# A change to a kernel

A Trainium2 kernel in Tile. Each change is traced through the code before it is run; then its result is given, and at the end why.

## The inputs

From the reference program:

~~~python
kernel_name = 'mk_flamingo_gated_d2_seqx_r4_b9f3e1'
~~~

The reference program's inputs, by name, type and shape:

~~~text
x: float32 [32, 112, 256]
ctx_512: float32 [32, 375, 128]
g_xattn: float32 [2]
g_ffn: float32 [2]
L0_xattn_Wq: float32 [256, 256]
L0_xattn_bq: float32 [256]
L0_xattn_Wk: float32 [128, 256]
L0_xattn_bk: float32 [256]
L0_xattn_Wv: float32 [128, 256]
L0_xattn_bv: float32 [256]
L0_xattn_Wo: float32 [256, 256]
L0_xattn_bo: float32 [256]
L0_ffn_wf: float32 [256, 256]
L0_ffn_uf: float32 [256, 256]
L0_ffn_bf: float32 [256]
L0_ffn_wi: float32 [256, 256]
L0_ffn_ui: float32 [256, 256]
L0_ffn_bi: float32 [256]
L0_ffn_wc: float32 [256, 256]
L0_ffn_uc: float32 [256, 256]
L0_ffn_bc: float32 [256]
L0_ffn_wo: float32 [256, 256]
L0_ffn_uo: float32 [256, 256]
L0_ffn_bo: float32 [256]
L0_ffn_in_c: float32 [256]
L1_xattn_Wq: float32 [256, 1024]
L1_xattn_Wk: float32 [128, 1024]
L1_xattn_Wv: float32 [128, 1024]
L1_xattn_Wo: float32 [1024, 256]
L1_xattn_bo: float32 [256]
L1_ffn_centroids: float32 [64, 256]
L1_ffn_expert_biases: float32 [64]
L1_ffn_Ws_up: float32 [256, 128]
L1_ffn_Ws_down: float32 [128, 256]
L1_ffn_W_up: float32 [64, 256, 128]
L1_ffn_W_down: float32 [64, 128, 256]
~~~

## The kernel

This version passes the check below.

~~~python
from contextlib import ExitStack
import concourse.bass as bass
import concourse.tile as tile
from concourse import mybir
from concourse._compat import with_exitstack
from concourse.masks import make_identity
F32 = mybir.dt.float32
BF16 = mybir.dt.bfloat16
I32 = mybir.dt.int32
AF = mybir.ActivationFunctionType
ALU = mybir.AluOpType
AX = mybir.AxisListType
PSUM = bass.MemoryType.PSUM
DRAM = bass.MemoryType.DRAM
B, S, D = 32, 112, 256
LKV, DC = 375, 128
NH = 16
KC, NKC = 125, 3
G = 4
NG = B // G
GT = G * S
INNER = 1024
E, F, TOPK = 64, 128, 8
NT = B * S
NBLK = (NT * TOPK + 127 * E) // 128
NBLK += NBLK % 2
EW = 2 * F + D
P_SLOT, P_W, P_DST, PW = D, D + 8, D + 16, D + 24
NOWHERE = 1.0e6
EPS = 1e-5
REPLACED = -3.0e38
C_BQ, C_BK, C_BV, C_INC, C_BG = 0, 2, 4, 6, 8
R_BO0, R_BOF, R_BO1, R_EB, R_G = 0, 256, 512, 768, 832
NROW = 836
@with_exitstack
def flamingo_kernel(ctx: ExitStack, tc: tile.TileContext, a: dict, out: bass.AP):
    nc = tc.nc
    const = ctx.enter_context(tc.tile_pool(name="const", bufs=1))
    ident = const.tile([128, 128], F32, tag="ident", name="ident")
    make_identity(nc, ident)
    eps = const.tile([S, 1], F32, tag="eps", name="eps")
    nc.gpsimd.memset(eps, EPS)
    cols = const.tile([128, 14], F32, tag="cols", name="cols")
    nc.sync.dma_start(cols, a["cols"])
    rows = const.tile([S, NROW], F32, tag="rows", name="rows")
    nc.sync.dma_start(rows, a["rows"].partition_broadcast(S))
    tg = const.tile([S, 4], F32, tag="tg", name="tg")
    nc.scalar.activation(tg, rows[:, R_G : R_G + 4], AF.Tanh)
    stats = const.tile([S, B, 2], F32, tag="stats", name="stats")
    ones = const.tile([128, 128], F32, tag="ones", name="ones")
    nc.gpsimd.memset(ones, 1.0)
    ones16 = const.tile([S, S], BF16, tag="ones16", name="ones16")
    nc.gpsimd.memset(ones16, 1.0)
    earlier = const.tile([S, S], F32, tag="earlier", name="earlier")
    nc.gpsimd.affine_select(
        earlier, ones[:S, :S], [[1, S]], ALU.is_gt, 0.0, base=0, channel_multiplier=-1
    )
    earlier16 = const.tile([S, S], BF16, tag="earlier16", name="earlier16")
    nc.vector.tensor_copy(earlier16, earlier)
    e_row32 = const.tile([S, E], I32, tag="e_row32", name="e_row32")
    nc.gpsimd.iota(e_row32, [[NT, E]], base=1, channel_multiplier=0)
    e_row = const.tile([S, E], F32, tag="e_row", name="e_row")
    nc.vector.tensor_copy(e_row, e_row32)
    e_col32 = const.tile([128, 1], I32, tag="e_col32", name="e_col32")
    nc.gpsimd.iota(e_col32, [[0, 1]], base=0, channel_multiplier=1)
    e_col = const.tile([128, 1], F32, tag="e_col", name="e_col")
    nc.vector.tensor_copy(e_col, e_col32)
    place32 = const.tile([S, G, TOPK], I32, tag="place32", name="place32")
    nc.gpsimd.iota(place32, [[S * TOPK, G], [1, TOPK]], base=0, channel_multiplier=TOPK)
    place = const.tile([S, G, TOPK], F32, tag="place", name="place")
    nc.vector.tensor_copy(place, place32)
    seen = const.tile([S, G + 1, E], BF16, tag="seen", name="seen")
    nc.vector.memset(seen[:, G, :], 0.0)
    half = const.tile([S, G], F32, tag="half", name="half")
    nc.gpsimd.memset(half, -0.5)
    cent = const.tile([128, 2, E], F32, tag="cent", name="cent")
    nc.sync.dma_start(cent, a["centT"].rearrange("(c p) e -> p c e", p=128))
    dram = ctx.enter_context(tc.tile_pool(name="dram", bufs=1, space=DRAM))
    xrows = dram.tile([E * NT, PW], F32, tag="xrows", name="xrows")
    yrows = dram.tile([NT * TOPK, D], F32, tag="yrows", name="yrows")
    blank = const.tile([128, PW], F32, tag="blank", name="blank")
    nc.gpsimd.memset(blank, 0.0)
    nc.gpsimd.dma_start(
        xrows.rearrange("(e r) c -> r e c", e=E)[:128],
        blank.unsqueeze(1).to_broadcast([128, E, PW]),
    )
    def disjoint(group, ins):
        tc.declare_no_dep(ins.ins, group=group, reason="other rows")
        tc.add_to_no_dep_group(group, ins.ins)
    xs = [const.tile([S, G, D], F32, tag=f"x{g}", name=f"x{g}") for g in range(NG)]
    small = ctx.enter_context(tc.tile_pool(name="small", bufs=4))
    attention = ExitStack()
    work = attention.enter_context(tc.tile_pool(name="work", bufs=2))
    def row_stats(b):
        st = small.tile([S, 6], F32, tag="bn", name=f"bn_{b}")
        nc.vector.bn_stats(st, xs[b // G][:, b % G, :])
        nc.vector.bn_aggr(stats[:, b, :], st)
    def inverse_std(tag):
        sd = small.tile([S, B], F32, tag="sd", name=f"sd_{tag}", bufs=1)
        nc.scalar.activation(sd, stats[:, :, 1], AF.Sqrt, bias=eps)
        rstd = small.tile([S, B], F32, tag="rstd", name=f"rstd_{tag}", bufs=2)
        nc.vector.reciprocal(rstd, sd)
        return rstd
    def normed_T(g, rstd, dst, psum, tag, pool=None, ptag="mm"):
        xn = (pool or work).tile([S, G, D], F32, tag="xn", name=f"xn_{tag}_{g}")
        for j in range(G):
            b = g * G + j
            nc.vector.tensor_scalar(
                xn[:, j, :], xs[g][:, j, :], stats[:, b, 0:1], rstd[:, b : b + 1],
                ALU.subtract, ALU.mult,
            )
        for c in range(2):
            pt = psum.tile([128, GT], F32, tag=ptag, name=f"ptx_{tag}_{g}_{c}")
            for j in range(G):
                nc.tensor.transpose(
                    pt[:, j * S : (j + 1) * S], xn[:, j, c * 128 : (c + 1) * 128], ident[:S, :S]
                )
            nc.vector.tensor_copy(dst[:, c, :], pt)
    def add_gated(b, branch, gate):
        xb = xs[b // G][:, b % G, :]
        nc.vector.scalar_tensor_tensor(xb, branch, tg[:, gate : gate + 1], xb, ALU.mult, ALU.add)
        row_stats(b)
    def softmax_group(pools, tag, score):
        p = pools["p"].tile([S, G, LKV], F32, tag="p", name=f"p_{tag}")
        nmax = small.tile([S, 4], F32, tag="nmax", name=f"nmax_{tag}")
        tot = small.tile([S, 4], F32, tag="tot", name=f"tot_{tag}")
        for h in range(2):
            ps = pools["ps_s"].tile([S, 2, 512], F32, tag="s", name=f"ps_{tag}_{h}")
            for i in range(2):
                score(2 * h + i, ps[:, i, :LKV])
            nc.vector.tensor_reduce(
                nmax[:, 2 * h : 2 * h + 2], ps[:, :, :LKV], AX.X, ALU.max, negate=True
            )
            for i in range(2):
                j = 2 * h + i
                nc.scalar.activation(
                    p[:, j, :], ps[:, i, :LKV], AF.Exp,
                    bias=nmax[:, j : j + 1], accum_out=tot[:, j : j + 1],
                )
        inv = small.tile([S, 4], F32, tag="inv", name=f"inv_{tag}")
        nc.vector.reciprocal(inv, tot)
        for j in range(4):
            nc.vector.tensor_scalar(p[:, j, :], p[:, j, :], inv[:, j : j + 1], None, ALU.mult)
        return p
    def transposed_group(pools, tag, p, n):
        pT = pools["p"].tile([KC, NKC, 4 * S], F32, tag="pT", name=f"pT_{tag}")
        for kc in range(NKC):
            pt = pools["ps_t"].tile([KC, 4 * S], F32, tag="t", name=f"pt_{tag}_{kc}")
            for j in range(4):
                nc.tensor.transpose(
                    pt[:, j * S : (j + 1) * S], p[:, j, kc * KC : (kc + 1) * KC], ident[:S, :S]
                )
            if (n + kc) % 2:
                nc.scalar.copy(pT[:, kc, :], pt)
            else:
                nc.vector.tensor_copy(pT[:, kc, :], pt)
        return pT
    def output_rows(pools, tag, b, oT, w, nchunk, bias, gate):
        po = pools["ps_m"].tile([S, D], F32, tag="mm", name=f"po_{tag}_{b}")
        for c in range(nchunk):
            nc.tensor.matmul(
                po, oT[:, c, :], w[:, c, :], start=(c == 0), stop=(c == nchunk - 1)
            )
        t = work.tile([S, D], F32, tag="t", name=f"to_{tag}_{b}")
        nc.vector.tensor_tensor(t, po, rows[:, bias : bias + D], ALU.add)
        add_gated(b, t, gate)
    def run_attention(first, second):
        held = None
        for b in range(B):
            for g in range(4):
                p = first(b, g)
                if held is not None:
                    second(*held)
                held = (b, g, p)
        second(*held)
    def route(g, pool, psum):
        t0 = g * G
        rs = small.tile([S, G], F32, tag="rs", name=f"rs_{g}")
        nc.gpsimd.tensor_scalar(rs, stats[:, t0 : t0 + G, 1], EPS, None, ALU.add)
        nc.gpsimd.tensor_tensor(rs, rs, half, ALU.pow)
        row = pool.tile([S, G, PW], F32, tag="row", name=f"row_{g}")
        for j in range(G):
            nc.vector.tensor_scalar(
                row[:, j, :D], xs[g][:, j, :], stats[:, t0 + j, 0:1], rs[:, j : j + 1],
                ALU.subtract, ALU.mult,
            )
        nc.gpsimd.tensor_scalar(
            row[:, :, P_DST : P_DST + 8], place, float(g * GT * TOPK), None, ALU.add
        )
        yield
        xT = pool.tile([128, 2, GT], F32, tag="xTr", name=f"xTr_{g}", bufs=1)
        for c in range(2):
            pt = psum.tile([128, GT], F32, tag="mm", name=f"ptr_{g}_{c}")
            for j in range(G):
                nc.tensor.transpose(
                    pt[:, j * S : (j + 1) * S], row[:, j, c * 128 : (c + 1) * 128], ident[:S, :S]
                )
            nc.vector.tensor_copy(xT[:, c, :], pt)
        yield
        pa = psum.tile([S, G, E], F32, tag="mm", name=f"pa_{g}")
        for j in range(G):
            for k in range(2):
                nc.tensor.matmul(
                    pa[:, j, :], xT[:, k, j * S : (j + 1) * S], cent[:, k, :],
                    start=(k == 0), stop=(k == 1),
                )
        def mat(name, dtype=F32):
            return pool.tile([S, G, E], dtype, tag=name, name=f"{name}_{g}", bufs=1)
        w, biased, rest, chosen, slot = (
            mat("w"), mat("biased"), mat("rest"), mat("chosen", BF16), mat("slot")
        )
        nc.scalar.activation(w, pa, AF.Exp, scale=-1.0)
        nc.vector.tensor_tensor(
            biased, pa, rows[:, R_EB : R_EB + E].unsqueeze(1).to_broadcast([S, G, E]), ALU.add
        )
        yield
        nc.vector.tensor_scalar(w, w, 1.0, None, ALU.add)
        nc.vector.reciprocal(w, w)
        top = small.tile([S, G, TOPK], F32, tag="top", name=f"top_{g}")
        for j in range(G):
            nc.vector.max(top[:, j, :], biased[:, j, :])
            nc.vector.match_replace(rest[:, j, :], top[:, j, :], biased[:, j, :], REPLACED)
        nc.vector.tensor_tensor(chosen, rest, biased, ALU.not_equal)
        nc.vector.tensor_tensor(w, w, chosen, ALU.mult)
        nc.gpsimd.tensor_copy(seen[:, 0, :], seen[:, G, :])
        for j in range(G):
            nc.gpsimd.tensor_tensor(
                seen[:, j + 1, :], seen[:, j, :], chosen[:, j, :], ALU.add
            )
        yield
        tot = small.tile([S, G], F32, tag="wtot", name=f"wtot_{g}")
        nc.vector.tensor_reduce(tot, w, AX.X, ALU.add)
        nc.vector.tensor_scalar(tot, tot, 1e-8, None, ALU.add)
        nc.vector.reciprocal(tot, tot)
        nc.vector.tensor_tensor(w, w, tot.unsqueeze(2).to_broadcast([S, G, E]), ALU.mult)
        pr = psum.tile([S, G, E], F32, tag="mm", name=f"pr_{g}")
        for j in range(G):
            nc.tensor.matmul(pr[:, j, :], earlier16, chosen[:, j, :], start=True, stop=False)
            nc.tensor.matmul(pr[:, j, :], ones16, seen[:, j, :], start=False, stop=True)
        nc.vector.tensor_tensor(
            slot, pr, e_row.unsqueeze(1).to_broadcast([S, G, E]), ALU.add
        )
        nc.vector.tensor_tensor(slot, slot, chosen, ALU.mult)
        yield
        slots = small.tile([S, G, TOPK], F32, tag="slots", name=f"slots_{g}")
        at = small.tile([S, G, TOPK], I32, tag="at", name=f"at_{g}")
        for j in range(G):
            nc.vector.max(slots[:, j, :], slot[:, j, :])
            pick = pool.tile([S, TOPK, E], F32, tag="pick", name=f"pick_{g}_{j}")
            nc.vector.tensor_tensor(
                pick, slot[:, j, :].unsqueeze(1).to_broadcast([S, TOPK, E]),
                slots[:, j, :].unsqueeze(2).to_broadcast([S, TOPK, E]), ALU.is_equal,
            )
            nc.vector.tensor_tensor(
                pick, pick, w[:, j, :].unsqueeze(1).to_broadcast([S, TOPK, E]), ALU.mult
            )
            nc.vector.tensor_reduce(row[:, j, P_W : P_W + 8], pick, AX.X, ALU.add)
            nc.vector.tensor_scalar(
                row[:, j, P_SLOT : P_SLOT + 8], slots[:, j, :], -1.0, None, ALU.add
            )
            nc.vector.tensor_scalar(at[:, j, :], slots[:, j, :], -1.0, None, ALU.add)
            for k in range(TOPK):
                disjoint("xrows", nc.gpsimd.indirect_dma_start(
                    out=xrows[:, :],
                    out_offset=bass.IndirectOffsetOnAxis(ap=at[:, j, k : k + 1], axis=0),
                    in_=row[:, j, :], in_offset=None,
                    bounds_check=E * NT - 1, oob_is_err=False,
                ))
            yield
    with ExitStack() as att:
        cpool = att.enter_context(tc.tile_pool(name="ctxT", bufs=1))
        cts = [cpool.tile([DC, G, LKV], F32, tag=f"c{g}", name=f"c{g}") for g in range(NG)]
        with ExitStack() as ph:
            wp = ph.enter_context(tc.tile_pool(name="w0", bufs=1))
            wq = wp.tile([128, 2, D], F32, tag="wq", name="wq0")
            wk = wp.tile([DC, D], F32, tag="wk", name="wk0")
            wv = wp.tile([DC, 2 * D], F32, tag="wv", name="wv0")
            wo = wp.tile([128, 2, D], F32, tag="wo", name="wo0")
            for g in range(NG):
                nc.sync.dma_start(
                    xs[g], a["x"][g * G : (g + 1) * G].rearrange("b s d -> s b d")
                )
                if g == 0:
                    nc.sync.dma_start(wq, a["wq0"].rearrange("(c p) m -> p c m", p=128))
                    nc.sync.dma_start(wk, a["wk0"])
                    nc.sync.dma_start(cts[0], a["ctxT"][:, 0:G, :])
                    nc.sync.dma_start(wv, a["wv0"])
                    nc.sync.dma_start(wo, a["wo0"].rearrange("(c p) m -> p c m", p=128))
            for g in range(1, NG):
                nc.sync.dma_start(cts[g], a["ctxT"][:, g * G : (g + 1) * G, :])
            par = wp.tile([128, 2], F32, tag="par", name="par")
            nc.vector.tensor_reduce(
                par, ident.rearrange("p (a r j) -> p r a j", r=2, j=16), AX.XY, ALU.add
            )
            nc.vector.tensor_scalar(par, par, 0.25, None, ALU.mult)
            pools = {
                "p": ph.enter_context(tc.tile_pool(name="p0", bufs=2)),
                "kv": ph.enter_context(tc.tile_pool(name="kv0", bufs=2)),
                "ps_s": ph.enter_context(tc.tile_pool(name="ps_s0", bufs=2, space=PSUM)),
                "ps_t": ph.enter_context(tc.tile_pool(name="ps_t0", bufs=2, space=PSUM)),
                "ps_m": ph.enter_context(tc.tile_pool(name="ps_m0", bufs=2, space=PSUM)),
            }
            kvp, ps_m = pools["kv"], pools["ps_m"]
            for b in range(B):
                row_stats(b)
            rstd = inverse_std("a0")
            live = {}
            def queries0(g):
                xT = kvp.tile([128, 2, GT], F32, tag="xT", name=f"xTa_{g}", bufs=1)
                normed_T(g, rstd, xT, ps_m, "a0")
                qm = kvp.tile([128, 2, 2, GT], F32, tag="qm", name=f"qm_{g}")
                for c in range(2):
                    pq = ps_m.tile([128, GT], F32, tag="mm", name=f"pq0_{g}_{c}")
                    for k in range(2):
                        nc.tensor.matmul(
                            pq, wq[:, k, c * 128 : (c + 1) * 128], xT[:, k, :],
                            start=(k == 0), stop=(k == 1),
                        )
                    for r in range(2):
                        nc.vector.tensor_scalar(
                            qm[:, c, r, :], pq, cols[:, C_BQ + c : C_BQ + c + 1],
                            par[:, r : r + 1], ALU.add, ALU.mult,
                        )
                live["q"] = qm
            def keys0(b):
                ct = cts[b // G][:, b % G, :]
                kT = kvp.tile([128, 2, LKV], F32, tag="kT", name=f"kT0_{b}")
                for c in range(2):
                    pk = ps_m.tile([128, LKV], F32, tag="mm", name=f"pk0_{b}_{c}")
                    nc.tensor.matmul(
                        pk, wk[:, c * 128 : (c + 1) * 128], ct, start=True, stop=True
                    )
                    nc.scalar.activation(
                        kT[:, c, :], pk, AF.Identity, bias=cols[:, C_BK + c : C_BK + c + 1]
                    )
                v = kvp.tile([KC, NKC, 2 * D], F32, tag="v", name=f"v0_{b}")
                for kc in range(NKC):
                    pv = ps_m.tile([KC, 2 * D], F32, tag="mm", name=f"pv0_{b}_{kc}")
                    nc.tensor.matmul(
                        pv, ct[:, kc * KC : (kc + 1) * KC], wv, start=True, stop=True
                    )
                    nc.scalar.copy(v[:, kc, :], pv)
                oT = kvp.tile([128, 2, S], F32, tag="oT", name=f"oT0_{b}")
                live[b] = (kT, v, oT)
            def first0(b, g):
                if g == 0:
                    if b % G == 0:
                        queries0(b // G)
                    keys0(b)
                kT, qm, j0 = live[b][0], live["q"], (b % G) * S
                def score(j, dst):
                    h = 4 * g + j
                    c, r0 = h // 8, 32 * (h // 2 % 4)
                    nc.tensor.matmul(
                        dst, qm[r0 : r0 + 32, c, h % 2, j0 : j0 + S], kT[r0 : r0 + 32, c, :],
                        start=True, stop=True,
                    )
                return softmax_group(pools, f"a0_{b}_{g}", score)
            def second0(b, g, p):
                _, v, oT = live[b]
                pT = transposed_group(pools, f"a0_{b}_{g}", p, g)
                po = ps_m.tile([128, S], F32, tag="mm", name=f"pav0_{b}_{g}")
                c, base = g // 2, 64 * (g % 2)
                for i in range(2):
                    dst = po[base + 32 * i : base + 32 * i + 32, :]
                    for r in range(2):
                        j = 2 * i + r
                        h = 4 * g + j
                        for kc in range(NKC):
                            nc.tensor.matmul(
                                dst, v[:, kc, 32 * h : 32 * h + 32],
                                pT[:, kc, j * S : (j + 1) * S],
                                start=(r == 0 and kc == 0), stop=(r == 1 and kc == NKC - 1),
                            )
                nc.vector.tensor_scalar(
                    oT[base : base + 64, c, :], po[base : base + 64, :],
                    cols[base : base + 64, C_BV + c : C_BV + c + 1], None, ALU.add,
                )
                if g == 3:
                    output_rows(pools, "a0", b, oT, wo, 2, R_BO0, 0)
                    del live[b]
            run_attention(first0, second0)
        with ExitStack() as ph:
            wp = ph.enter_context(tc.tile_pool(name="wr", bufs=1))
            wg = wp.tile([128, 2, 3 * D], F32, tag="wg", name="wg")
            ug = wp.tile([128, 2, 3 * D], F32, tag="ug", name="ug")
            wot = wp.tile([128, 2, D], F32, tag="wot", name="wot")
            uot = wp.tile([128, 2, D], F32, tag="uot", name="uot")
            for dst, name in ((wg, "wg"), (ug, "ug"), (wot, "wot"), (uot, "uot")):
                nc.sync.dma_start(dst, a[name].rearrange("(c p) m -> p c m", p=128))
            rp = ph.enter_context(tc.tile_pool(name="r", bufs=2))
            ps_g = ph.enter_context(tc.tile_pool(name="ps_g", bufs=2, space=PSUM))
            ps_m = ph.enter_context(tc.tile_pool(name="ps_mr", bufs=2, space=PSUM))
            rstd = inverse_std("r")
            xTs = []
            def norm_r(g):
                xT = wp.tile([128, 2, GT], F32, tag=f"xT{g}", name=f"xTr_{g}")
                normed_T(g, rstd, xT, ps_m, "r")
                xTs.append(xT)
            def from_x(t):
                ps = []
                for q in range(3):
                    pg = ps_g.tile([128, 2, S], F32, tag=f"g{q}", name=f"pg{q}_{t}")
                    for m in range(2):
                        for k in range(2):
                            nc.tensor.matmul(
                                pg[:, m, :], wg[:, k, q * D + m * 128 : q * D + m * 128 + 128],
                                xTs[t // G][:, k, (t % G) * S : (t % G + 1) * S],
                                start=(m == 0 and k == 0), stop=False, skip_group_check=True,
                            )
                    ps.append(pg)
                return ps
            cT = rp.tile([128, 2, S], F32, tag="c", name="c_init")
            nc.vector.tensor_copy(
                cT, cols[:, C_INC : C_INC + 2].unsqueeze(2).to_broadcast([128, 2, S])
            )
            norm_r(0)
            ps = from_x(0)
            for t in range(B):
                if t % G == 0 and t // G + 1 < NG:
                    norm_r(t // G + 1)
                gates = []
                for q in range(3):
                    for m in range(2):
                        for k in range(2):
                            nc.tensor.matmul(
                                ps[q][:, m, :],
                                ug[:, k, q * D + m * 128 : q * D + m * 128 + 128], cT[:, k, :],
                                start=False, stop=(m == 1 and k == 1), skip_group_check=True,
                            )
                    gt = rp.tile([128, 2, S], F32, tag=f"gate{q}", name=f"gate{q}_{t}")
                    for m in range(2):
                        nc.scalar.activation(
                            gt[:, m, :], ps[q][:, m, :], AF.Tanh if q == 0 else AF.Sigmoid,
                            bias=cols[:, C_BG + 2 * q + m : C_BG + 2 * q + m + 1],
                        )
                    gates.append(gt)
                if t + 1 < B:
                    ps = from_x(t + 1)
                tanh_g, sig_i, sig_f = gates
                nc.vector.tensor_tensor(tanh_g, tanh_g, sig_i, ALU.mult)
                nc.vector.tensor_tensor(sig_f, sig_f, cT, ALU.mult)
                cT = rp.tile([128, 2, S], F32, tag="c", name=f"c_{t}")
                nc.vector.tensor_tensor(cT, tanh_g, sig_f, ALU.add)
            pc = ps_m.tile([S, D], F32, tag="mm", name="pc")
            for k in range(2):
                nc.tensor.matmul(pc, cT[:, k, :], uot[:, k, :], start=(k == 0), stop=(k == 1))
            cterm = rp.tile([S, D], F32, tag="cterm", name="cterm", bufs=1)
            nc.vector.tensor_tensor(cterm, pc, rows[:, R_BOF : R_BOF + D], ALU.add)
            for t in range(B):
                po = ps_m.tile([S, D], F32, tag="mm", name=f"ph_{t}")
                for k in range(2):
                    nc.tensor.matmul(
                        po, xTs[t // G][:, k, (t % G) * S : (t % G + 1) * S], wot[:, k, :],
                        start=(k == 0), stop=(k == 1),
                    )
                h = work.tile([S, D], F32, tag="t", name=f"h_{t}")
                nc.vector.tensor_tensor(h, po, cterm, ALU.add)
                nc.scalar.activation(h, h, AF.Tanh)
                add_gated(t, h, 2)
        with ExitStack() as ph:
            wp = ph.enter_context(tc.tile_pool(name="w1", bufs=1))
            wq = wp.tile([128, 2, INNER], F32, tag="wq", name="wq1")
            wk = wp.tile([DC, INNER], F32, tag="wk", name="wk1")
            wv = wp.tile([DC, INNER], F32, tag="wv", name="wv1")
            wo = wp.tile([128, 8, D], F32, tag="wo", name="wo1")
            nc.sync.dma_start(wq, a["wq1"].rearrange("(c p) m -> p c m", p=128))
            nc.sync.dma_start(wk, a["wk1"])
            nc.sync.dma_start(wv, a["wv1"])
            nc.sync.dma_start(wo, a["wo1"].rearrange("(c p) m -> p c m", p=128))
            pools = {
                "p": ph.enter_context(tc.tile_pool(name="p1", bufs=2)),
                "kv": ph.enter_context(tc.tile_pool(name="kv1", bufs=2)),
                "ps_s": ph.enter_context(tc.tile_pool(name="ps_s1", bufs=2, space=PSUM)),
                "ps_t": ph.enter_context(tc.tile_pool(name="ps_t1", bufs=2, space=PSUM)),
                "ps_m": ph.enter_context(tc.tile_pool(name="ps_m1", bufs=2, space=PSUM)),
            }
            kvp, ps_m = pools["kv"], pools["ps_m"]
            rtp = ph.enter_context(tc.tile_pool(name="route", bufs=1))
            rstd = inverse_std("a1")
            live = {}
            def queries1(b):
                if b % G == 0:
                    xT = kvp.tile([128, 2, GT], F32, tag="xT", name=f"xTb_{b}")
                    normed_T(b // G, rstd, xT, ps_m, "a1")
                    live["x"] = xT
                xT, t0 = live["x"], (b % G) * S
                qT = kvp.tile([128, 8, 2 * S], F32, tag="qT", name=f"qT1_{b}")
                for c in range(8):
                    pq = ps_m.tile([128, 2 * S], F32, tag="mm", name=f"pq1_{b}_{c}")
                    for k in range(2):
                        nc.tensor.matmul(
                            pq, wq[:, k, c * 128 : (c + 1) * 128], xT[:, k, t0 : t0 + 2 * S],
                            start=(k == 0), stop=(k == 1),
                        )
                    nc.vector.tensor_scalar(qT[:, c, :], pq, 0.125, None, ALU.mult)
                live["q"] = qT
            def first1(b, g):
                if g == 0:
                    if b % 2 == 0:
                        queries1(b)
                    live[b] = kvp.tile([128, 8, S], F32, tag="oT", name=f"oT1_{b}")
                ct = cts[b // G][:, b % G, :]
                kT = kvp.tile([128, 2, LKV], F32, tag="kT", name=f"kT1_{b}_{g}")
                for i in range(2):
                    c = 2 * g + i
                    pk = ps_m.tile([128, LKV], F32, tag="mm", name=f"pk1_{b}_{c}")
                    nc.tensor.matmul(
                        pk, wk[:, c * 128 : (c + 1) * 128], ct, start=True, stop=True
                    )
                    nc.scalar.copy(kT[:, i, :], pk)
                v = kvp.tile([KC, NKC, 256], F32, tag="v", name=f"v1_{b}_{g}")
                for kc in range(NKC):
                    pv = ps_m.tile([KC, 256], F32, tag="mm", name=f"pv1_{b}_{g}_{kc}")
                    nc.tensor.matmul(
                        pv, ct[:, kc * KC : (kc + 1) * KC], wv[:, g * 256 : (g + 1) * 256],
                        start=True, stop=True,
                    )
                    if kc == 1:
                        nc.vector.tensor_copy(v[:, kc, :], pv)
                    else:
                        nc.scalar.copy(v[:, kc, :], pv)
                qT, j0 = live["q"], (b % 2) * S
                def score(j, dst):
                    i, r0 = j // 2, 64 * (j % 2)
                    nc.tensor.matmul(
                        dst, qT[r0 : r0 + 64, 2 * g + i, j0 : j0 + S], kT[r0 : r0 + 64, i, :],
                        start=True, stop=True,
                    )
                return v, softmax_group(pools, f"a1_{b}_{g}", score)
            def second1(b, g, vp):
                v, p = vp
                pT = transposed_group(pools, f"a1_{b}_{g}", p, g)
                oT = live[b]
                po = ps_m.tile([128, 2, S], F32, tag="mm", name=f"pav1_{b}_{g}")
                for j in range(4):
                    r0 = 64 * (j % 2)
                    for kc in range(NKC):
                        nc.tensor.matmul(
                            po[r0 : r0 + 64, j // 2, :], v[:, kc, 64 * j : 64 * j + 64],
                            pT[:, kc, j * S : (j + 1) * S],
                            start=(kc == 0), stop=(kc == NKC - 1),
                        )
                nc.vector.tensor_copy(oT[:, 2 * g : 2 * g + 2, :], po)
                if g == 3:
                    output_rows(pools, "a1", b, oT, wo, 8, R_BO1, 1)
                    del live[b]
                    if b % G == G - 1:
                        routing.append(route(b // G, rtp, ps_m))
                for r in routing:
                    next(r, None)
            routing = []
            run_attention(first1, second1)
            for _ in routing[-1]:
                pass
    attention.close()
    moe = ExitStack()
    wp = moe.enter_context(tc.tile_pool(name="we", bufs=1))
    su = wp.tile([128, 2, F], F32, tag="su", name="su")
    sdn = wp.tile([F, D], F32, tag="sdn", name="sdn")
    nc.sync.dma_start(su, a["ws_up"].rearrange("(c p) f -> p c f", p=128))
    nc.sync.dma_start(sdn, a["ws_down"])
    wall = wp.tile([128, E * EW], F32, tag="wall", name="wall")
    w_of = wall.rearrange("p (e c) -> p e c", c=EW)
    for i in range(0, E, 8):
        nc.scalar.dma_start(
            w_of[:, i : i + 8, : 2 * F], a["w_up"][:, i : i + 8].rearrange("p e k f -> p e (k f)")
        )
        nc.scalar.dma_start(w_of[:, i : i + 8, 2 * F :], a["w_down"][:, i : i + 8])
    ps_x = moe.enter_context(tc.tile_pool(name="ps_x", bufs=2, space=PSUM))
    ps_h = moe.enter_context(tc.tile_pool(name="ps_h", bufs=2, space=PSUM))
    ps_v = moe.enter_context(tc.tile_pool(name="ps_v", bufs=2, space=PSUM))
    ps_y = moe.enter_context(tc.tile_pool(name="ps_y", bufs=2, space=PSUM))
    w_at = wp.tile([128, NBLK], I32, tag="w_at", name="w_at")
    x_at = wp.tile([128, NBLK], I32, tag="x_at", name="x_at")
    first = wp.tile([128, NBLK], F32, tag="first", name="first")
    nowhere = wp.tile([128, NBLK], F32, tag="nowhere", name="nowhere")
    tables = ExitStack()
    ep = tables.enter_context(tc.tile_pool(name="tables", bufs=1))
    count = ep.tile([128, NBLK], I32, tag="count", name="count")
    nc.gpsimd.iota(count, [[128, NBLK]], base=0, channel_multiplier=0)
    steps = ep.tile([128, NBLK], F32, tag="steps", name="steps")
    nc.vector.tensor_copy(steps, count)
    pc = ps_x.tile([E, 1], F32, tag="x", name="pc_n")
    nc.tensor.matmul(pc, seen[:, G, :], ones16[:, 0:1], start=True, stop=True)
    n_e = ep.tile([E, 1], F32, tag="n_e", name="n_e")
    nc.vector.tensor_copy(n_e, pc)
    above = ep.tile([E, NT // 128], F32, tag="above", name="above", bufs=1)
    nc.vector.tensor_scalar(above, steps[:E, : NT // 128], n_e, None, ALU.is_lt)
    blocks = ep.tile([E, 1], F32, tag="blocks", name="blocks", bufs=1)
    nc.vector.tensor_reduce(blocks, above, AX.X, ALU.add)
    pb = ps_x.tile([E, 1], F32, tag="x", name="pb_before")
    nc.tensor.matmul(pb, earlier[:E, :E], blocks, start=True, stop=True)
    before = ep.tile([E, 2], F32, tag="before", name="before", bufs=1)
    nc.vector.tensor_copy(before[:, 0:1], pb)
    nc.vector.tensor_tensor(before[:, 1:2], before[:, 0:1], blocks, ALU.add)
    nc.vector.tensor_scalar(before, before, 128.0, None, ALU.mult)
    is_e = ep.tile([E, NBLK], F32, tag="is_e", name="is_e", bufs=1)
    past = ep.tile([E, NBLK], F32, tag="past", name="past", bufs=1)
    nc.vector.tensor_scalar(is_e, steps[:E], before[:, 0:1], None, ALU.is_ge)
    nc.vector.tensor_scalar(past, steps[:E], before[:, 1:2], None, ALU.is_ge)
    nc.vector.tensor_tensor(is_e, is_e, past, ALU.subtract)
    base = ep.tile([E, 4], F32, tag="base", name="base")
    nc.vector.tensor_scalar(base[:, 0:1], e_col[:E], float(EW), None, ALU.mult)
    nc.vector.tensor_scalar(base[:, 1:2], e_col[:E], float(NT), None, ALU.mult)
    nc.vector.tensor_copy(base[:, 2:3], before[:, 0:1])
    nc.vector.tensor_copy(base[:, 3:4], n_e)
    of = []
    for i in range(4):
        wide = ep.tile([E, 128], F32, tag=f"wide{i}", name=f"wide_{i}")
        nc.vector.tensor_scalar(wide, ones[:E], base[:, i : i + 1], None, ALU.mult)
        pg = ps_x.tile([128, NBLK], F32, tag="x", name=f"pg_{i}")
        nc.tensor.matmul(pg, wide, is_e, start=True, stop=True)
        if i == 0:
            nc.vector.tensor_copy(w_at, pg)
        else:
            t = ep.tile([128, NBLK], F32, tag=f"of{i}", name=f"of_{i}")
            nc.vector.tensor_copy(t, pg)
            of.append(t)
    region, start, n_of = of
    nc.vector.tensor_tensor(start, steps, start, ALU.subtract)
    nc.vector.tensor_scalar(first, n_of, -128.0, None, ALU.add)
    nc.vector.tensor_tensor(first, first, start, ALU.min)
    nc.vector.tensor_scalar(first, first, 0.0, None, ALU.max)
    pos = ep.tile([128, NBLK], F32, tag="pos", name="pos")
    nc.vector.tensor_scalar(pos, first, e_col, None, ALU.add)
    nc.vector.tensor_tensor(first, first, region, ALU.add)
    nc.vector.tensor_copy(x_at, first)
    nc.vector.tensor_scalar(first, first, e_col, None, ALU.add)
    nc.vector.tensor_tensor(start, pos, start, ALU.is_lt)
    nc.vector.tensor_tensor(nowhere, pos, n_of, ALU.is_ge)
    nc.vector.tensor_tensor(nowhere, nowhere, start, ALU.max)
    nc.vector.tensor_scalar(nowhere, nowhere, NOWHERE + 1, -1.0, ALU.mult, ALU.add)
    tables.close()
    shared = ExitStack()
    ep = shared.enter_context(tc.tile_pool(name="shared", bufs=2))
    rstd = inverse_std("e")
    for g in range(NG):
        xT = ep.tile([128, 2, GT], F32, tag="xT", name=f"xTe_{g}", bufs=1)
        normed_T(g, rstd, xT, ps_x, "e", ep, "x")
        pu = ps_h.tile([F, GT], F32, tag="h", name=f"pu_{g}")
        for k in range(2):
            nc.tensor.matmul(pu, su[:, k, :], xT[:, k, :], start=(k == 0), stop=(k == 1))
        h = ep.tile([F, GT], F32, tag="hs", name=f"hs_{g}")
        nc.scalar.activation(h, pu, AF.Sigmoid)
        nc.vector.tensor_tensor(h, pu, h, ALU.mult)
        for j in range(0, G, 2):
            po = ps_y.tile([S, 2, D], F32, tag="y", name=f"pos_{g}_{j}")
            for i in range(2):
                nc.tensor.matmul(
                    po[:, i, :], h[:, (j + i) * S : (j + i + 1) * S], sdn, start=True, stop=True
                )
            xb = xs[g][:, j : j + 2, :]
            nc.vector.scalar_tensor_tensor(xb, po, tg[:, 3:4], xb, ALU.mult, ALU.add)
    shared.close()
    ep = moe.enter_context(tc.tile_pool(name="blocks", bufs=2))
    live = {}
    def rows_in(n):
        x = ep.tile([128, 2, PW], F32, tag="xblk", name=f"xblk_{n}", bufs=4)
        for i in range(2):
            at = nc.sync.value_load(
                x_at[0:1, 2 * n + i : 2 * n + i + 1], min_val=0, max_val=E * NT - 128
            )
            nc.sync.dma_start(x[:, i, :], xrows[bass.ds(at, 128), :])
        mine = small.tile([128, 2, 8], F32, tag="mine", name=f"mine_{n}")
        nc.vector.tensor_tensor(
            mine, x[:, :, P_SLOT : P_SLOT + 8],
            first[:, 2 * n : 2 * n + 2].unsqueeze(2).to_broadcast([128, 2, 8]), ALU.is_equal,
        )
        both = small.tile([128, 2, 2, 8], F32, tag="both", name=f"both_{n}")
        nc.vector.tensor_tensor(
            both, x[:, :, P_W : P_W + 16].rearrange("p i (a k) -> p i a k", k=8),
            mine.unsqueeze(2).to_broadcast([128, 2, 2, 8]), ALU.mult,
        )
        own = small.tile([128, 2, 2], F32, tag="own", name=f"own_{n}", bufs=8)
        nc.vector.tensor_reduce(own, both, AX.X, ALU.add)
        dst = small.tile([128, 2], F32, tag="dst", name=f"dst_{n}")
        nc.vector.tensor_tensor(dst, own[:, :, 1], nowhere[:, 2 * n : 2 * n + 2], ALU.max)
        dst32 = small.tile([128, 2], I32, tag="dst32", name=f"dst32_{n}", bufs=8)
        nc.vector.tensor_scalar(dst32, dst, NOWHERE, None, ALU.min)
        live[n] = [x, own, dst32]
    def turned(n):
        x = live[n][0]
        px = ps_x.tile([128, 2, 2, 128], F32, tag="x", name=f"px_{n}")
        for i in range(2):
            for k in range(2):
                nc.tensor.transpose(px[:, i, k, :], x[:, i, k * 128 : (k + 1) * 128], ident)
        xT = ep.tile([128, 2, 2, 128], F32, tag="xbT", name=f"xbT_{n}")
        nc.scalar.copy(xT, px)
        live[n].append(xT)
    def up(n):
        own, xT = live[n][1], live[n][3]
        ph = ps_h.tile([128, 2, F], F32, tag="h", name=f"ph_{n}")
        ats = []
        for i in range(2):
            at = nc.tensor.value_load(
                w_at[0:1, 2 * n + i : 2 * n + i + 1], min_val=0, max_val=(E - 1) * EW
            )
            ats.append(at)
            for k in range(2):
                nc.tensor.matmul(
                    ph[:, i, :], xT[:, i, k, :], wall[:, bass.ds(at + k * F, F)],
                    start=(k == 0), stop=(k == 1),
                )
        s = ep.tile([128, 2, F], F32, tag="s", name=f"s_{n}")
        nc.scalar.activation(s, ph, AF.Sigmoid)
        h = ep.tile([128, 2, F], F32, tag="h", name=f"h_{n}")
        for i in range(2):
            nc.vector.scalar_tensor_tensor(
                h[:, i, :], ph[:, i, :], own[:, i, 0:1], s[:, i, :], ALU.mult, ALU.mult
            )
        live[n] += [h, ats]
    def hidden_turned(n):
        h = live[n][4]
        pv = ps_v.tile([F, 2, 128], F32, tag="v", name=f"pv_{n}")
        for i in range(2):
            nc.tensor.transpose(pv[:, i, :], h[:, i, :], ident)
        hT = ep.tile([F, 2, 128], F32, tag="hT", name=f"hT_{n}")
        nc.vector.tensor_copy(hT, pv)
        live[n].append(hT)
    def down(n):
        _, _, dst32, _, _, ats, hT = live.pop(n)
        py = ps_y.tile([128, 2, D], F32, tag="y", name=f"py_{n}")
        for i in range(2):
            nc.tensor.matmul(
                py[:, i, :], hT[:, i, :], wall[:, bass.ds(ats[i] + 2 * F, D)],
                start=True, stop=True,
            )
        y = ep.tile([128, 2, D], F32, tag="yblk", name=f"yblk_{n}", bufs=4)
        if n % 2:
            nc.scalar.copy(y, py)
        else:
            nc.vector.tensor_copy(y, py)
        for i in range(2):
            disjoint("yrows", nc.gpsimd.indirect_dma_start(
                out=yrows[:, :],
                out_offset=bass.IndirectOffsetOnAxis(ap=dst32[:, i : i + 1], axis=0),
                in_=y[:, i, :], in_offset=None,
                bounds_check=NT * TOPK - 1, oob_is_err=False,
            ))
    N = NBLK // 2
    order = ExitStack()
    order.enter_context(tc.manual_schedule(engines={nc.tensor.engine, nc.sync.engine}))
    for n in range(N + 3):
        if n == 0:
            rows_in(0)
            rows_in(1)
        if n + 2 < N:
            rows_in(n + 2)
        if n < N:
            turned(n)
        if 0 <= n - 1 < N:
            up(n - 1)
        if 0 <= n - 2 < N:
            hidden_turned(n - 2)
        if 0 <= n - 3 < N:
            down(n - 3)
    order.close()
    moe.close()
    ep = ctx.enter_context(tc.tile_pool(name="sum", bufs=3))
    for b in range(B):
        y = ep.tile([S, TOPK, D], F32, tag="y8", name=f"y8_{b}")
        nc.sync.dma_start(
            y, yrows[b * S * TOPK : (b + 1) * S * TOPK, :].rearrange("(p k) d -> p k d", k=TOPK)
        )
        nc.vector.tensor_tensor(y[:, 0:4], y[:, 0:4], y[:, 4:8], ALU.add)
        nc.vector.tensor_tensor(y[:, 0:2], y[:, 0:2], y[:, 2:4], ALU.add)
        nc.vector.tensor_tensor(y[:, 0], y[:, 0], y[:, 1], ALU.add)
        xb = xs[b // G][:, b % G, :]
        nc.vector.scalar_tensor_tensor(xb, y[:, 0], tg[:, 3:4], xb, ALU.mult, ALU.add)
        if b % G == G - 1:
            g = b // G
            nc.scalar.dma_start(out[g * G : (g + 1) * G].rearrange("b s d -> s b d"), xs[g])
def kernel(**inputs):
    import numpy as np
    import concourse.bacc as bacc
    from concourse.bass_utils import run_bass_kernel_spmd as run
    i = {k: np.asarray(v) for k, v in inputs.items()}
    def col(*names):
        return [i[n].reshape(2, 128).T for n in names]
    wv = i["L0_xattn_Wv"].reshape(DC, NH // 2, 2, 16)
    wv0 = np.zeros((DC, NH // 2, 2, 2, 16), np.float32)
    wv0[:, :, 0, 0] = wv[:, :, 0]
    wv0[:, :, 1, 1] = wv[:, :, 1]
    arrays = {
        "x": i["x"],
        "ctxT": i["ctx_512"].transpose(2, 0, 1),
        "cols": np.concatenate(
            col("L0_xattn_bq", "L0_xattn_bk", "L0_xattn_bv", "L0_ffn_in_c",
                "L0_ffn_bc", "L0_ffn_bi", "L0_ffn_bf"), 1),
        "rows": np.concatenate(
            [i[n] for n in ("L0_xattn_bo", "L0_ffn_bo", "L1_xattn_bo",
                            "L1_ffn_expert_biases", "g_xattn", "g_ffn")]),
        "wq0": i["L0_xattn_Wq"],
        "wk0": i["L0_xattn_Wk"],
        "wv0": wv0.reshape(DC, 2 * D),
        "wo0": i["L0_xattn_Wo"],
        "wg": np.concatenate([i["L0_ffn_wc"].T, i["L0_ffn_wi"].T, i["L0_ffn_wf"].T], 1),
        "ug": np.concatenate([i["L0_ffn_uc"].T, i["L0_ffn_ui"].T, i["L0_ffn_uf"].T], 1),
        "wot": i["L0_ffn_wo"].T,
        "uot": i["L0_ffn_uo"].T,
        "wq1": i["L1_xattn_Wq"],
        "wk1": i["L1_xattn_Wk"],
        "wv1": i["L1_xattn_Wv"],
        "wo1": i["L1_xattn_Wo"],
        "centT": i["L1_ffn_centroids"].T,
        "ws_up": i["L1_ffn_Ws_up"],
        "ws_down": i["L1_ffn_Ws_down"],
        "w_up": i["L1_ffn_W_up"].reshape(E, 2, 128, F).transpose(2, 0, 1, 3),
        "w_down": i["L1_ffn_W_down"].transpose(1, 0, 2),
    }
    arrays = {f"in_{k}": np.ascontiguousarray(v) for k, v in arrays.items()}
    nc = bacc.Bacc("TRN2", target_bir_lowering=False, num_devices=1)
    aps = {
        k[3:]: nc.dram_tensor(k, v.shape, mybir.dt.from_np(v.dtype), kind="ExternalInput").ap()
        for k, v in arrays.items()
    }
    out = nc.dram_tensor("out", (B, S, D), F32, kind="ExternalOutput").ap()
    with tile.TileContext(nc) as tc:
        flamingo_kernel(tc, aps, out)
    return run(nc, [arrays], core_ids=[0]).results[0]["out"]
~~~

## The check

Each version is built for the chip and then run in the instruction-level simulator with its race detector on. The run must end, and the outputs must be finite and agree with the reference within bounds. A version can fail by a data race, a semaphore race, a deadlock, NaN or inf, wrong values, a read of memory that it has not written, or a refusal by the build. The simulator fills memory that was never written with NaN and refuses most reads of bytes that still belong to an earlier tile. Tile gives a tile its slot at its first write; tiles of one tag take their slots in the order in which the code first writes them, while other ready work may be reordered; a deadlock over slots is found when the kernel is built.

## Change 1, to the kernel above

~~~diff
--- before.py
+++ after.py
@@ -468,89 +468,139 @@
             nc.sync.dma_start(wk, a["wk1"])
             nc.sync.dma_start(wv, a["wv1"])
             nc.sync.dma_start(wo, a["wo1"].rearrange("(c p) m -> p c m", p=128))
-            pools = {
-                "p": ph.enter_context(tc.tile_pool(name="p1", bufs=2)),
-                "kv": ph.enter_context(tc.tile_pool(name="kv1", bufs=2)),
-                "ps_s": ph.enter_context(tc.tile_pool(name="ps_s1", bufs=2, space=PSUM)),
-                "ps_t": ph.enter_context(tc.tile_pool(name="ps_t1", bufs=2, space=PSUM)),
-                "ps_m": ph.enter_context(tc.tile_pool(name="ps_m1", bufs=2, space=PSUM)),
-            }
-            kvp, ps_m = pools["kv"], pools["ps_m"]
+            pp = ph.enter_context(tc.tile_pool(name="p1", bufs=2))
+            kvp = ph.enter_context(tc.tile_pool(name="kv1", bufs=2))
+            ps_s = ph.enter_context(tc.tile_pool(name="ps_s1", bufs=4, space=PSUM))
+            ps_t = ph.enter_context(tc.tile_pool(name="ps_t1", bufs=2, space=PSUM))
+            ps_m = ph.enter_context(tc.tile_pool(name="ps_m1", bufs=2, space=PSUM))
             rtp = ph.enter_context(tc.tile_pool(name="route", bufs=1))
             rstd = inverse_std("a1")
-            live = {}
-            def queries1(b):
-                if b % G == 0:
-                    xT = kvp.tile([128, 2, GT], F32, tag="xT", name=f"xTb_{b}")
-                    normed_T(b // G, rstd, xT, ps_m, "a1")
-                    live["x"] = xT
-                xT, t0 = live["x"], (b % G) * S
-                qT = kvp.tile([128, 8, 2 * S], F32, tag="qT", name=f"qT1_{b}")
-                for c in range(8):
-                    pq = ps_m.tile([128, 2 * S], F32, tag="mm", name=f"pq1_{b}_{c}")
-                    for k in range(2):
-                        nc.tensor.matmul(
-                            pq, wq[:, k, c * 128 : (c + 1) * 128], xT[:, k, t0 : t0 + 2 * S],
-                            start=(k == 0), stop=(k == 1),
-                        )
-                    nc.vector.tensor_scalar(qT[:, c, :], pq, 0.125, None, ALU.mult)
-                live["q"] = qT
-            def first1(b, g):
-                if g == 0:
-                    if b % 2 == 0:
-                        queries1(b)
-                    live[b] = kvp.tile([128, 8, S], F32, tag="oT", name=f"oT1_{b}")
+            xTs, qTs, kTs, vs, ps, pTs, outs = {}, {}, {}, {}, {}, {}, {}
+            routing = []
+            def turned1(g):
+                xTs[g] = kvp.tile([128, 2, GT], F32, tag="xT", name=f"xTb_{g}", bufs=1)
+                normed_T(g, rstd, xTs[g], ps_m, "a1")
+            def queries1(h, c):
+                if c == 0:
+                    qTs[h] = kvp.tile([128, 8, 2 * S], F32, tag="qT", name=f"qT1_{h}")
+                xT, t0 = xTs[h // 2], h % 2 * 2 * S
+                pq = ps_m.tile([128, 2 * S], F32, tag="mm", name=f"pq1_{h}_{c}")
+                for k in range(2):
+                    nc.tensor.matmul(
+                        pq, wq[:, k, c * 128 : (c + 1) * 128], xT[:, k, t0 : t0 + 2 * S],
+                        start=(k == 0), stop=(k == 1),
+                    )
+                nc.vector.tensor_scalar(qTs[h][:, c, :], pq, 0.125, None, ALU.mult)
+            def keys1(n):
+                b, g = n // 4, n % 4
                 ct = cts[b // G][:, b % G, :]
-                kT = kvp.tile([128, 2, LKV], F32, tag="kT", name=f"kT1_{b}_{g}")
+                kT = kTs[n] = kvp.tile([128, 2, LKV], F32, tag="kT", name=f"kT1_{n}")
                 for i in range(2):
                     c = 2 * g + i
-                    pk = ps_m.tile([128, LKV], F32, tag="mm", name=f"pk1_{b}_{c}")
+                    pk = ps_m.tile([128, LKV], F32, tag="mm", name=f"pk1_{n}_{i}")
                     nc.tensor.matmul(
                         pk, wk[:, c * 128 : (c + 1) * 128], ct, start=True, stop=True
                     )
                     nc.scalar.copy(kT[:, i, :], pk)
-                v = kvp.tile([KC, NKC, 256], F32, tag="v", name=f"v1_{b}_{g}")
+            def values1(n):
+                b, g = n // 4, n % 4
+                ct = cts[b // G][:, b % G, :]
+                v = vs[n] = kvp.tile([KC, NKC, 256], F32, tag="v", name=f"v1_{n}", bufs=3)
+                for lo, m in ((0, 2), (2, 1)):
+                    pv = ps_m.tile([KC, m, 256], F32, tag="mm", name=f"pv1_{n}_{lo}")
+                    for i in range(m):
+                        nc.tensor.matmul(
+                            pv[:, i, :], ct[:, (lo + i) * KC : (lo + i + 1) * KC],
+                            wv[:, g * 256 : (g + 1) * 256], start=True, stop=True,
+                        )
+                    if m == 1:
+                        nc.vector.tensor_copy(v[:, lo : lo + m, :], pv)
+                    else:
+                        nc.scalar.copy(v[:, lo : lo + m, :], pv)
+            def scores1(n):
+                b, g = n // 4, n % 4
+                kT, qT, j0 = kTs.pop(n), qTs[b // 2], b % 2 * S
+                p = ps[n] = pp.tile([S, G, LKV], F32, tag="p", name=f"p_a1_{n}")
+                nmax = small.tile([S, 4], F32, tag="nmax", name=f"nmax_a1_{n}")
+                tot = small.tile([S, 4], F32, tag="tot", name=f"tot_a1_{n}")
+                inv = small.tile([S, 4], F32, tag="inv", name=f"inv_a1_{n}")
+                for j in range(4):
+                    i, r0 = j // 2, 64 * (j % 2)
+                    sc = ps_s.tile([S, LKV], F32, tag="s", name=f"ps_a1_{n}_{j}")
+                    nc.tensor.matmul(
+                        sc, qT[r0 : r0 + 64, 2 * g + i, j0 : j0 + S], kT[r0 : r0 + 64, i, :],
+                        start=True, stop=True,
+                    )
+                    nc.vector.tensor_reduce(nmax[:, j : j + 1], sc, AX.X, ALU.max, negate=True)
+                    nc.scalar.activation(
+                        p[:, j, :], sc, AF.Exp,
+                        bias=nmax[:, j : j + 1], accum_out=tot[:, j : j + 1],
+                    )
+                nc.vector.reciprocal(inv, tot)
+                for j in range(4):
+                    nc.vector.tensor_scalar(
+                        p[:, j, :], p[:, j, :], inv[:, j : j + 1], None, ALU.mult
+                    )
+            def turn1(n):
+                p = ps.pop(n)
+                pT = pTs[n] = pp.tile([KC, NKC, 4 * S], F32, tag="pT", name=f"pT_a1_{n}")
                 for kc in range(NKC):
-                    pv = ps_m.tile([KC, 256], F32, tag="mm", name=f"pv1_{b}_{g}_{kc}")
-                    nc.tensor.matmul(
-                        pv, ct[:, kc * KC : (kc + 1) * KC], wv[:, g * 256 : (g + 1) * 256],
-                        start=True, stop=True,
-                    )
-                    if kc == 1:
-                        nc.vector.tensor_copy(v[:, kc, :], pv)
+                    pt = ps_t.tile([KC, 4 * S], F32, tag="t", name=f"pt_a1_{n}_{kc}")
+                    for j in range(4):
+                        nc.tensor.transpose(
+                            pt[:, j * S : (j + 1) * S], p[:, j, kc * KC : (kc + 1) * KC],
+                            ident[:S, :S],
+                        )
+                    if (n + kc) % 2:
+                        nc.scalar.copy(pT[:, kc, :], pt)
                     else:
-                        nc.scalar.copy(v[:, kc, :], pv)
-                qT, j0 = live["q"], (b % 2) * S
-                def score(j, dst):
-                    i, r0 = j // 2, 64 * (j % 2)
-                    nc.tensor.matmul(
-                        dst, qT[r0 : r0 + 64, 2 * g + i, j0 : j0 + S], kT[r0 : r0 + 64, i, :],
-                        start=True, stop=True,
-                    )
-                return v, softmax_group(pools, f"a1_{b}_{g}", score)
-            def second1(b, g, vp):
-                v, p = vp
-                pT = transposed_group(pools, f"a1_{b}_{g}", p, g)
-                oT = live[b]
-                po = ps_m.tile([128, 2, S], F32, tag="mm", name=f"pav1_{b}_{g}")
-                for j in range(4):
-                    r0 = 64 * (j % 2)
+                        nc.vector.tensor_copy(pT[:, kc, :], pt)
+            def values_of(n):
+                b, g = n // 4, n % 4
+                pT, v = pTs.pop(n), vs.pop(n)
+                if g == 0:
+                    outs[b] = kvp.tile([128, 8, S], F32, tag="oT", name=f"oT1_{b}")
+                po = ps_m.tile([128, 2, S], F32, tag="mm", name=f"pav1_{n}")
+                for i in range(2):
                     for kc in range(NKC):
-                        nc.tensor.matmul(
-                            po[r0 : r0 + 64, j // 2, :], v[:, kc, 64 * j : 64 * j + 64],
-                            pT[:, kc, j * S : (j + 1) * S],
-                            start=(kc == 0), stop=(kc == NKC - 1),
-                        )
-                nc.vector.tensor_copy(oT[:, 2 * g : 2 * g + 2, :], po)
-                if g == 3:
-                    output_rows(pools, "a1", b, oT, wo, 8, R_BO1, 1)
-                    del live[b]
-                    if b % G == G - 1:
-                        routing.append(route(b // G, rtp, ps_m))
+                        for r in range(2):
+                            j = 2 * i + r
+                            nc.tensor.matmul(
+                                po[64 * r : 64 * r + 64, i, :], v[:, kc, 64 * j : 64 * j + 64],
+                                pT[:, kc, j * S : (j + 1) * S],
+                                start=(kc == 0), stop=(kc == NKC - 1),
+                            )
+                nc.vector.tensor_copy(outs[b][:, 2 * g : 2 * g + 2, :], po)
+            pools = {"ps_m": ps_m}
+            order = ph.enter_context(tc.manual_schedule(engines={nc.tensor.engine}))
+            turned1(0)
+            for c in range(8):
+                queries1(0, c)
+            keys1(0)
+            values1(0)
+            for n in range(4 * B + 3):
+                b, g = n // 4, n % 4
+                if n < 4 * B:
+                    scores1(n)
+                if n + 1 < 4 * B:
+                    keys1(n + 1)
+                if 0 <= n - 1 < 4 * B:
+                    turn1(n - 1)
+                if 0 <= n - 2 < 4 * B:
+                    values_of(n - 2)
+                if n + 1 < 4 * B:
+                    values1(n + 1)
+                h, c = n // 8 + 1, n % 8
+                if h < B // 2:
+                    if c == 0 and h % 2 == 0:
+                        turned1(h // 2)
+                    queries1(h, c)
                 for r in routing:
                     next(r, None)
-            routing = []
-            run_attention(first1, second1)
+                if g == 2 and b >= 1:
+                    output_rows(pools, "a1", b - 1, outs.pop(b - 1), wo, 8, R_BO1, 1)
+                    if b % G == 0:
+                        routing.append(route(b // G - 1, rtp, ps_m))
             for _ in routing[-1]:
                 pass
     attention.close()
~~~

### Trace

1. The hunks, in order.
- The pools dict becomes named pools: `ps_s` has bufs=4, `ps_t` 2, `ps_m` 2. `live` becomes one dict per tile kind.
- `turned1` writes tag xT at bufs=1. `queries1(h, c)` does one qT column block.
- `keys1` writes kT (2 slots). `values1` writes v (3 slots) through a two-part PSUM tile and a one-part tile.
- `scores1` uses four one-bank score tiles with per-head max and Exp. `turn1` fills pT.
- `values_of` interleaves two accumulation groups by `r`.
- The driver is a loop of 4*B+3 = 131 trips under `manual_schedule` for the tensor engine. Output rows and routing are at `g == 2`.

2. PSUM space. `sc` is [112, 375] fp32 = 1500 B, one bank, times 4. `pt` is 448*4 = 1792 B, times 2. The largest "mm" tile is `pv` at 2*256*4 = 2048 B, exactly one bank, times 2. That gives 4+2+2 = 8 banks, all there are. The previous phase's PSUM pools close with its `ph`. In SBUF, xT drops one slot of 2*448*4 = 3584 B and v gains one of 3*256*4 = 3072 B, so the phase shrinks.

3. Indices of queries. The prologue runs `turned1(0)` and `queries1(0, 0..7)`. Trip 0: h=1, c=0, xTs[0], t0 = 1%2*2*112 = 224. Trip 7 ends h=1. Trip 8: h=2, `turned1(1)`, t0=0. Trip 119: h=15, c=7, xTs[7], t0=224. Trip 120: h=16, and `if h < B // 2` stops it. `scores1(8)` has b=2 and reads qTs[1], complete after trip 7. Each read finds its column blocks written.

4. Is xT safe with one slot? `turned1(1)` in trip 8 follows `queries1(1, 7)` in trip 7, the last reader of xTs[0]. Tile makes the vector copy wait for that release, and the reader is earlier on the tensor queue. Are the inputs still unmodified? `turned1(k)` falls at trip 16k-8, where b = 4k-2, and the output rows done so far reach at most batch 4k-4, within group k-1. So xs and stats of group k are intact, and `rstd` was computed for all batches beforehand.

5. Slot lifetimes in program order.
- kT: `scores1(n)` precedes `keys1(n+1)`, so two slots suffice.
- p: in trip n, p(n) is written while p(n-1) waits for `turn1(n-1)`; p(n-2) was turned in trip n-1. Two.
- pT: pT(n-1) is written, then pT(n-2) is read; pT(n-3) was read in trip n-1. Two.
- v: before `values1(n+1)`, v(n-2) has been consumed, leaving n-1, n and n+1. Three, which is the printed bufs.
- qT: at trip 8(h-1) the slot of qTs[h-2] is taken, whose last read was `scores1(8h-9)` in the trip before.
- oT: `outs[b]` appears in trip 4b+2 through `values_of(4b)`, while `outs[b-1]` is drained in the same trip. Two.

6. Could the fixed tensor order deadlock? Take the tightest: `scores1(n)` needs the four "s" slots of n-1. Their Exp writes p(n-1), which needs `turn1(n-3)`, issued in trip n-2. `keys1(n+1)` takes "mm" slots released by scalar copies with no later dependence. `turn1(n-1)` needs p(n-1) normalised, from the vector work of trip n-1. Every wait points backwards in program order, and tiles of one tag get slots in code order, so the earliest unfinished instruction can always proceed. The `route` stages allocate and drain each "mm" tile before their yield: `pt`, `pa` and `pr` are all copied or read before control returns. No cycle forms.

7. Is the `values_of` interleaving legal? For i=0, kc=0: r=0 starts at partitions 0–63 and r=1 starts at 64–127, same bank, same columns, both left open until kc=2. The Trainium skill's PSUM page says `first_mm` clears the bits of a bank only on the 32-partition quadrants written, and that groups in different quadrants of one bank are independent. So r=1 does not clear r=0's bits. For i=1 the new starts clear the bits of quadrants whose i=0 group has ended; the data stay. The two are column tiles at 0 and 64 with the contraction spanning 125 rows, and the same page allows different column tiles in one bank on disjoint partitions. The group check itself is not printed. Head mapping: j = 2i+r goes to po[64r, i], equal to the old `j % 2` and `j // 2`.

8. Do the other matmuls collide? In `scores1`, j=0 uses rows 0–63 and j=1 rows 64–127, different row tiles. Each writes its own `sc` tile, and two live tiles never share a bank. A reused slot waits for its max and Exp. In `values1` two closed groups share a bank in disjoint columns; the second start clears bits, not data, and nothing accumulates afterwards. The copies are then [125, 2, 256] to `v[:, 0:2, :]` and [125, 1, 256] to `v[:, 2:3, :]`; the shapes match.

9. Softmax operands. `nmax[:, j : j + 1]` is written by the vector reduce before the Exp that uses it as bias, and Tile tracks that. `tot` has all four columns before `reciprocal(inv, tot)`. The small tags have four slots and each lives within one trip.

10. Tail of the loop. Trip 127: `scores1(127)`, no keys. Trip 128: `turn1(127)`, `values_of(126)`. Trip 129: `values_of(127)`, while `turn1(128)` is excluded. Trip 130: b=32, g=2, `output_rows` for batch 31, then `routing.append(route(7, ...))`, which the final `for _ in routing[-1]` drains. For a middle batch, trip 4b+2 uses `outs[b-1]`, last written by `values_of(4b-1)` in trip 4b+1.

11. Routing. `route(k)` is appended at b=4k+4, after the output rows of batch 4k+3, so its xs and stats are final. It yields nine times: five stages, then four from the j loop. It starts in the next trip and ends within ten, under the 16 trips between appends. Route 6 is appended in trip 114 and finishes by trip 124. The single-slot route tiles and the `seen` chain keep their order.

12. Names. The rebinding of `ps`, `xTs` and `pools` touches closures of finished phases only; `output_rows` needs just `pools["ps_m"]`. `order` is rebound later as a fresh ExitStack, and `manual_schedule`, entered last in `ph`, exits before the pools. `live` is reassigned before the expert blocks use it.

13. Weighing. No definite fault was found. The riskiest new access is the pair of open groups in one bank in `values_of`, closed by `po[64 * r : 64 * r + 64, i, :]`, which keeps them in separate quadrants. What remains is a check on open groups, or an unseen detail of the manual order. A pass is forecast.

Verdict before the run: it passes the check (chance of passing: 87 in 100).

### Result

The version passed the check. It also gave the right result on a Trainium2 chip.

## Why change 1 passed

A near version deadlocked:

~~~text
DeadlockException: Deadlock detected!
Tile xn_a1_3_13732 (needed by I-13733, InstTensorScalarPtr from kernel.py::108) is waiting for a slot of tag 'xn' of pool 'work' (bufs=2); all of that tag's slots are held by xn_a1_1_10830, xn_a1_2_12218.
Tile v1_2_10265 (needed by I-10269, InstTensorCopy from kernel.py::519) is waiting for a slot of tag 'v' of pool 'kv1' (bufs=2); all of that tag's slots are held by v1_0_10161, v1_1_10201.
Tile pq1_1_1_10273 (needed by I-10274, InstMatmult from kernel.py::489) is waiting for a slot of tag 'mm' of pool 'ps_m1' (bufs=2); all of that tag's slots are held by pv1_2_0_10266, pv1_2_2_10270.
[cut]
~~~

From that version to this one:

~~~diff
--- before.py
+++ after.py
@@ -506,5 +506,5 @@
                 b, g = n // 4, n % 4
                 ct = cts[b // G][:, b % G, :]
-                v = vs[n] = kvp.tile([KC, NKC, 256], F32, tag="v", name=f"v1_{n}")
+                v = vs[n] = kvp.tile([KC, NKC, 256], F32, tag="v", name=f"v1_{n}", bufs=3)
                 for lo, m in ((0, 2), (2, 1)):
                     pv = ps_m.tile([KC, m, 256], F32, tag="mm", name=f"pv1_{n}_{lo}")
@@ -587,8 +587,8 @@
                 if 0 <= n - 1 < 4 * B:
                     turn1(n - 1)
+                if 0 <= n - 2 < 4 * B:
+                    values_of(n - 2)
                 if n + 1 < 4 * B:
                     values1(n + 1)
-                if 0 <= n - 2 < 4 * B:
-                    values_of(n - 2)
                 h, c = n // 8 + 1, n % 8
                 if h < B // 2:
~~~

The easiest place to break is the `v` tag under the fixed tensor order. `values1(n+1)` runs in trip n, while `values_of` consumes v(n-2) in the same trip. Here `values_of(n - 2)` stands first, so v(n-1), v(n) and v(n+1) are live: three tiles, and `bufs=3` gives three slots. In trip 1 v0, v1 and v2 fill them; in trip 2 `values_of(0)` frees v0 before `values1(3)` needs a slot.

The near version had two slots and ran `values1` before `values_of`. In trip 1 v1_2 wanted a slot while v1_0 and v1_1 held both, and `values_of(0)`, which frees v1_0, belongs to trip 2. The message names the waiting tile and both holders; the trips come from the code. The copies out of pv1_2_0 and pv1_2_2 therefore could not complete, both "mm" slots stayed taken, and pq1_1_1, the next query matmul of trip 1, could not start. With the tensor engine under `manual_schedule`, the matmuls of `values_of(0)` stood behind it. The xn line is likely a consequence, since later turns also need "mm".

A safe rule is that the fixed engine's instructions that release a slot stand, in code order, before the write that needs it. It comes from the code and the message.

The trace in hindsight. Step 5 decided it: its count "leaving n-1, n and n+1. Three" is right and matches `bufs=3`, and step 6 turns it into a no-cycle argument. Step 6 has a false detail: "`keys1(n+1)` takes "mm" slots released by scalar copies". In an ordinary middle trip, such as one with no routing or output rows before it, the preceding two "mm" tiles are the second `pv`, drained by `nc.vector.tensor_copy`, and `pq`, drained by `nc.vector.tensor_scalar`. The release still needs nothing later, so the conclusion stands.

Step 13 ranked the open PSUM groups as riskiest, but the near run shows the slot order was the nearer fault. Step 7 left the group check open; the pass settles that, and the chip run gave right values.

To carry over. When a change fixes the tensor engine's order by hand across pipelined stages, count for each tag the tiles live at each first write, and check that the matmuls releasing the needed slot stand earlier in that order.
